# A change to a kernel

A Trainium2 kernel in raw Bass. Each change is traced through the code before it is run; then its result is given, and at the end why.

## The inputs

From the reference program:

~~~python
kernel_name = 'mk_gnn_ffn_d4_gnn_r16_22e692'
~~~

The reference program's inputs, by name, type and shape:

~~~text
x: float32 [3125, 256]
src: int32 [50000]
dst: int32 [50000]
edge_attr_256: float32 [50000, 256]
L0_gnn_W: float32 [256, 8, 32]
L0_gnn_att_src: float32 [8, 32]
L0_gnn_att_dst: float32 [8, 32]
L0_gnn_bias: float32 [256]
L0_ffn_gate_w: float32 [256, 16]
L0_ffn_gate_b: float32 [16]
L0_ffn_w1: float32 [16, 256, 512]
L0_ffn_b1: float32 [16, 512]
L0_ffn_w2: float32 [16, 512, 256]
L0_ffn_b2: float32 [16, 256]
L0_ffn_gamma: float32 [256]
L0_ffn_beta: float32 [256]
L1_gnn_W: float32 [8, 256, 32]
L1_gnn_a_src: float32 [8, 32]
L1_gnn_a_dst: float32 [8, 32]
L1_ffn_Wr: float32 [256, 8]
L1_ffn_br: float32 [8]
L1_ffn_W1: float32 [8, 256, 512]
L1_ffn_b1: float32 [8, 512]
L1_ffn_W2: float32 [8, 512, 256]
L1_ffn_b2: float32 [8, 256]
L1_ffn_gamma: float32 [256]
L1_ffn_beta: float32 [256]
L2_gnn_W1: float32 [256, 8, 32]
L2_gnn_a_src1: float32 [8, 32]
L2_gnn_a_dst1: float32 [8, 32]
L2_gnn_b1: float32 [256]
L2_gnn_W2: float32 [256, 1, 256]
L2_gnn_a_src2: float32 [1, 256]
L2_gnn_a_dst2: float32 [1, 256]
L2_gnn_b2: float32 [256]
L2_ffn_W_gat: float32 [256, 16]
L2_ffn_att_src: float32 [4, 4]
L2_ffn_att_dst: float32 [4, 4]
L2_ffn_b_gat: float32 [16]
L2_ffn_ln_gamma: float32 [16]
L2_ffn_ln_beta: float32 [16]
L2_ffn_W1: float32 [4, 256, 512]
L2_ffn_b1: float32 [4, 512]
L2_ffn_W2: float32 [4, 512, 256]
L2_ffn_b2: float32 [4, 256]
L2_ffn_edge_index: int32 [2, 65536]
L3_gnn_Wq: float32 [256, 256]
L3_gnn_bq: float32 [256]
L3_gnn_Wk: float32 [256, 256]
L3_gnn_bk: float32 [256]
L3_gnn_Wv: float32 [256, 256]
L3_gnn_bv: float32 [256]
L3_gnn_We: float32 [256, 256]
L3_gnn_Ws: float32 [256, 256]
L3_gnn_bs: float32 [256]
L3_ffn_Wr: float32 [256, 8]
L3_ffn_br: float32 [8]
L3_ffn_W1: float32 [8, 256, 256]
L3_ffn_b1: float32 [8, 256]
L3_ffn_g1: float32 [8, 256]
L3_ffn_be1: float32 [8, 256]
L3_ffn_m1: float32 [8, 256]
L3_ffn_v1: float32 [8, 256]
L3_ffn_W2: float32 [8, 256, 256]
L3_ffn_b2: float32 [8, 256]
L3_ffn_g2: float32 [8, 256]
L3_ffn_be2: float32 [8, 256]
L3_ffn_m2: float32 [8, 256]
L3_ffn_v2: float32 [8, 256]
L3_ffn_Wo: float32 [8, 256, 256]
L3_ffn_bo: float32 [8, 256]
~~~

## The kernel

This version passes the check below. Parts that the changes do not touch are left out, as marked.

~~~python
import math
from contextlib import ExitStack
import numpy as np
import concourse.bass as bass
from concourse import mybir
F32 = mybir.dt.float32
BF16 = mybir.dt.bfloat16
I32 = mybir.dt.int32
U32 = mybir.dt.uint32
ALU = mybir.AluOpType
ACT = mybir.ActivationFunctionType
AX = mybir.AxisListType
P = 128
N_NODES = 3125
D = 256
DC = D // P
NT = -(-N_NODES // P)
NPAD = NT * P
LAST = N_NODES - (NT - 1) * P
N_EDGES = 50000
HEADS = 8
C = D // HEADS
ROW = D + HEADS
STEPS = (N_EDGES + NT * (P - 1)) // P + 1
BATCH = 8
SLOTS = 4
# ... lines 27 to 37 left out
NEG = -1.0e30
UN = 5
assert NT % UN == 0
CK = 16
NCK = STEPS // CK
GR = 4
MOE_E = 16
MOE_R = 4
PIECES = 3
MOE_T = (2 * NPAD + MOE_E * (P - 1)) // P
HC = C + 1
HW = HEADS * HC
RW = HW + HEADS
# ... lines 51 to 60 left out
    def sb(self, name, shape, dt=F32):
        return self.stack.enter_context(self.nc.sbuf_tensor(f"{self.name}_{name}", shape, dt))
    def psum(self, name, shape, dt=F32):
        return self.stack.enter_context(self.nc.psum_tensor(f"{self.name}_{name}", shape, dt))
    def sem(self, name):
        return self.stack.enter_context(self.nc.semaphore(f"{self.name}_{name}"))
class Chain:
    def __init__(self, eng, sem):
        self.eng, self.sem, self.n = eng, sem, 0
# ... lines 70 to 84 left out
def over_partitions(ap, n=P):
    return ap.partition_broadcast(n)
# ... lines 87 to 112 left out
def edge_schedule(nc, K, x_in, src, dst):
    G4 = 4
    KP = STEPS // G4
# ... lines 116 to 118 left out
    with Phase(nc, "sched") as ph:
# ... lines 120 to 141 left out
        part = ph.sb("part", [KP, G4, NT])
# ... lines 143 to 150 left out
        rows = ph.sb("rows", [KP, G4, 2, P])
        ids = ph.sb("ids", [KP, G4, P])
        valid = ph.sb("valid", [KP, G4, P])
        rel = ph.sb("rel", [KP, G4, P])
        rel1 = ph.sb("rel1", [KP, G4, P])
        rel_b = ph.sb("rel_b", [KP, G4, P], BF16)
# ... lines 157 to 165 left out
        pads, ld, made, dv, offs, rdy = (ph.sem(s) for s in ("pads", "ld", "made", "dv", "offs", "rdy"))
# ... lines 167 to 176 left out
        with nc.Block() as block:
# ... lines 178 to 235 left out
            def _(dve):
# ... lines 237 to 308 left out
                head = ends[:, 0, 0:STEPS].rearrange("h (c k) -> h c k", k=CK)
# ... lines 310 to 349 left out
def norm_and_transpose(nc, K, name, y, xn, xnT, norm=True):
# ... lines 351 to 354 left out
        stats_done, var_ready, std_ready, dv, xn_ready, turned, kept = (
            ph.sem(s) for s in ("stats_done", "var_ready", "std_ready", "dv", "xn_ready", "turned", "kept"))
# ... lines 357 to 388 left out
class TileNorm:
    def __init__(self, nc, ph, y, xn, xnT, eps, groups, depth, ident):
        self.nc, self.y, self.xn, self.xnT, self.eps, self.groups, self.ident = nc, y, xn, xnT, eps, groups, ident
# ... lines 392 to 394 left out
        self.stats_done, self.var_ready, self.std_ready, self.dv, self.xn_ready, self.turned, self.kept = (
            ph.sem("norm_" + s) for s in ("stats_done", "var_ready", "std_ready", "dv", "xn_ready", "turned", "kept"))
# ... lines 397 to 402 left out
    def rows(self, dve, g):
        ts = self.groups[g]
        at = slice(ts[0], ts[-1] + 1)
# ... lines 406 to 411 left out
    def root(self, act, g):
        at = slice(self.groups[g][0], self.groups[g][-1] + 1)
# ... lines 414 to 426 left out
class Kept:
    def __init__(self, nc, stack):
        def sb(name, shape, dt=F32):
            return stack.enter_context(nc.sbuf_tensor(name, shape, dt))
        self.x = sb("x", [P, NT, D])
        self.ident = sb("ident", [P, P])
        self.ones = sb("ones", [P, P])
        self.col = sb("col", [P, P])
        self.row = sb("row", [P, 1])
# ... lines 436 to 453 left out
        self.rel_rows = nc.dram_tensor("rel_rows", (STEPS, P), BF16, kind="Internal").ap()
def norm_project(nc, K, name, y, xn, xnT, norm, w_view, att, att_heads, h_rows, adp, own):
    with Phase(nc, name) as ph:
# ... lines 457 to 461 left out
        rest = ph.sb("rest", [P, NT, HEADS])
        nt = TileNorm(nc, ph, y, xn, xnT, 1e-5, NORM_GROUPS, AHEAD + 1, K.ident[:])
        ps = [ph.psum(f"ps{u}", [P, D + 2 * HEADS]) for u in range(UN)]
        w_in, w_ready, dv, projected, h_kept, stored, ones_set = (
            ph.sem(s) for s in ("w_in", "w_ready", "dv", "projected", "h_kept", "stored", "ones_set"))
        with nc.Block() as block:
# ... lines 468 to 487 left out
            def _(dve):
# ... lines 489 to 502 left out
                for a in range(2):
                    to = w[:, :, D + a * HEADS:D + (a + 1) * HEADS]
                    frm = red[:, a] if att_heads == HEADS else red[:, a].to_broadcast([P, DC, HEADS])
# ... lines 506 to 536 left out
            def _(act):
# ... lines 538 to 541 left out
                for t in range(NT):
# ... lines 543 to 548 left out
                    nc.scalar.copy(h[:, t, HW:RW + HEADS], ps[t % UN][:, D:D + 2 * HEADS]).then_inc(h_kept, 1)
def w_loads(w_view):
    return sum(len(w_view(c)) for c in range(DC)) + 2
class EdgeTerms:
    PER_CHUNK = 4
    WALKS = 4
    TILES = -(-N_EDGES // P)
    def __init__(self, walk, edge_attr, we, rows):
        own = self.PER_CHUNK * (NCK - 2)
        self.attr, self.we, self.rows = edge_attr, we, rows
        head = 2 if walk < self.WALKS - 1 else 1
        assert (self.WALKS - 1) * (2 + own) + own + 1 == self.TILES
        base = walk * (2 + own)
        self.first = base + (2 if head == 2 else 0)
        start = base if head == 2 else self.TILES - 1
        self.head = (start * P, min((start + head) * P, N_EDGES))
    def edges(self, c):
        start = (self.first + c * self.PER_CHUNK) * P
        return slice(start, start + self.PER_CHUNK * P)
# ... lines 568 to 604 stand in the diff
        z = ph.sb("z", [P, CK, HEADS])
        lg = ph.sb("lg", [P, 2, CK, HEADS])
        ad = ph.sb("ad", [P, CK, HEADS])
        last_max = ph.sb("last_max", [P, 2, CK, HEADS]) if loops else None
        local = ph.sb("local", [P, 2, P])
        placed = ph.sb("placed", [P, CK, 2])
        run = ph.sb("run", [HEADS, 2 * CK])
        top = ph.sb("top", [HEADS, 2, 2 * CK])
        top_c = ph.sb("top_c", [HEADS, 1])
        f = ph.sb("f", [HEADS, 1])
        f_diag = ph.sb("f_diag", [HEADS, HEADS])
        first_hot = ph.sb("first_hot", [HEADS, P])
        spread = ph.sb("spread", [HEADS, 2, CK, HEADS])
        init = ph.sb("init", [P, 2])
        fwd = ph.sb("fwd", [P, P])
        seg_max = ph.sb("seg_max", [P, P])
        x = ph.sb("x", [P, CK, HEADS])
# ... lines 622 to 650 stand in the diff
                for c in range(NCK):
                    for g in range(NG4):
# ... lines 653 to 663 stand in the diff
            @block.sync
            def _(sp):
                def head_view(buf, rows):
# ... lines 667 to 683 stand in the diff
                        sp.dma_start(to, frm).then_inc(ea_in[1], 16)
                    if c < NTERM:
                        if c >= 1:
# ... lines 687 to 767 stand in the diff
                        nc.vector.tensor_tensor(last_max[:, m], by_edge, bcast(K.last_t[:, bass.ds(c * CK, CK)], HEADS), ALU.mult)
                    nc.vector.tensor_tensor(x[:], lg[:, m], by_edge, ALU.subtract).then_inc(x_made, 1)
                def weigh(c, i, g):
                    if g == 0:
                        dve.wait_ge(p_made, c + 1)
                    dve.wait_ge(summed, c * CK + (GR * g + SUM0 - GR))
                    nc.vector.tensor_tensor(msg[:, g % 2, :, 0:HW].rearrange("p u (h c) -> p u h c", c=HC),
                                            stage[:, i % SL, g * GR:(g + 1) * GR, 0:HW].rearrange("p u (h c) -> p u h c", c=HC),
                                            bcast(ps_p[:, g * GR:(g + 1) * GR, :], HC), ALU.mult).then_inc(msg_built, 1)
                def rescale(c, blk):
                    dve.wait_ge(f_placed, c + 1)
                    dve.wait_ge(added, c * CK + GR)
                    to = acc[:, bass.ds(blk, 1), 0:HW].rearrange("p a (h c) -> p (a h) c", c=HC)
                    nc.vector.scalar_tensor_tensor(to, bcast(ps_f, HC), 1.0, to, ALU.add, ALU.mult).then_inc(scaled, 1)
                def adds(c, g, blks):
                    def add(u):
                        t = g * GR + u
                        if t == 0:
                            dve.wait_ge(scaled, c + 1)
                        dve.wait_ge(summed, c * CK + (t + 1 + SUM0))
                        dve.wait_ge(added, c * CK + (t + GR))
                        to = acc[:, bass.ds(blks[t], 1), :].rearrange("p a d -> p (a d)")
                        nc.vector.tensor_tensor(to, to, ps_sum[u][:], ALU.add).then_inc(added, 1)
                    return add
                def chunk(c, j, i, after):
                    weigh(c, i, 0)
# ... lines 794 to 813 stand in the diff
                nc.vector.memset(acc[:], 0.0).then_inc(cleared, 1)
                dve.wait_ge(cleared, 2)
# ... lines 816 to 830 stand in the diff
                    if not (isinstance(c, int) and c == 0):
                        act.wait_ge(summed, c * CK + (GR * g + GR + SUM0 - CK))
                    for u in range(GR):
                        t = c * CK + (g * GR + u)
                        ins = nc.scalar.activation(hot[:, g, u, :], K.col[:], ACT.Abs, bias=K.nrel_t[:, bass.ds(t, 1)])
                    ins.then_inc(hot_near, 1)
                    act.wait_ge(hot_near, c * NG4 + g + 1)
                    nc.scalar.activation(hot[:, g], hot[:, g], ACT.Relu, bias=K.ones[:, 0:1], scale=-1.0).then_inc(hot_built, 1)
                def last_maxima(c, m, g):
                    if loops:
                        act.wait_ge(summed, c * CK + (GR * g + SUM0 - GR))
                        nc.scalar.copy(msg[:, g % 2, :, HW:MW], last_max[:, m, g * GR:(g + 1) * GR, :]).then_inc(w_placed, 1)
                def rescaling(c, m):
                    act.wait_ge(topc_made, c + 1)
                    nc.scalar.activation(f[:], top_c[:], ACT.Exp, bias=top[:, 1 - m, 2 * CK - 1:2 * CK], scale=-1.0).then_inc(f_made, 1)
                def weights(c):
                    act.wait_ge(x_made, c + 1)
                    nc.scalar.activation(ps_p[:], x[:], ACT.Exp).then_inc(p_made, 1)
                def keep_turned(c, h):
                    act.wait_ge(ea_turned, 2 * c + (2 + h))
# ... lines 851 to 876 stand in the diff
                    ins = nc.scalar.copy(eaT[:, u, :, 0:n], ps_e[:].rearrange("p (u c e) -> p u c e", u=2, c=DC)[:, u, :, 0:n])
                ins.then_inc(eaT_kept, 1)
                act.wait_ge(e_made, 1)
                for u, n in enumerate(head_tiles):
                    ins = nc.scalar.copy(e_s[0:n, 1, u, :], ps_e[0:n, u * D:(u + 1) * D])
                ins.then_inc(e_kept, 1)
                rescaling(0, 0)
                edges_hot(0, 0)
# ... lines 885 to 891 left out
            def _(pe):
                def turn_attr(c, m, h, loaded, tiles=(P, P)):
                    if h == 0:
                        pe.wait_ge(ea_in[m], loaded)
                    if not (isinstance(c, int) and c < 0):
                        pe.wait_ge(e_kept, 2 * c + (1 + h))
# ... lines 898 to 907 left out
                def expand(c, m, blks):
                    pe.wait_ge(hotT_built, c + 1)
                    if not (isinstance(c, int) and c == 0):
                        pe.wait_ge(lg_made, c)
                    for u in range(CK):
                        last = nc.tensor.matmul(ps_ad[:, u].rearrange("p j h -> p (j h)"), hotT[:, u * P:(u + 1) * P],
                                                adp[:, bass.ds(blks[u], 1)].rearrange("p a j h -> p (a j h)"), start=True, stop=True)
# ... lines 915 to 921 stand in the diff
                def place_tops(c):
                    pe.wait_ge(tops_spread, c + 1)
                    for n in range(2):
                        last = nc.tensor.matmul(ps_init[:, n:n + 1], spread[:, n].rearrange("h k i -> h (k i)"), K.ones[0:HEADS, 0:1], start=True, stop=True)
                    last.then_inc(inits_made, 1)
                def turn_maxima(c):
                    pe.wait_ge(maxed, c + 1)
                    nc.tensor.transpose(maxT, seg_max[:], K.ident[:]).then_inc(max_turned, 1)
                def place_f(c):
                    pe.wait_ge(diag_made, c + 1)
                    nc.tensor.matmul(ps_f, first_hot[:], f_diag[:], start=True, stop=True).then_inc(f_placed, 1)
                def scatter(c, g, first=0, end=GR):
                    if first == 0:
                        pe.wait_ge(hot_built, c * NG4 + g + 1)
                        if loops:
                            pe.wait_ge(w_placed, c * NG4 + g + 1)
                        pe.wait_ge(msg_built, c * NG4 + g + 1)
                    for u in range(first, end):
                        pe.wait_ge(added, c * CK + (g * GR + u + 1))
# ... lines 941 to 970 stand in the diff
                pe.wait_ge(eaT_kept, 1)
                for u, n in enumerate(head_tiles):
                    for k in range(DC):
                        last = nc.tensor.matmul(ps_e[0:n, u * D:(u + 1) * D], eaT[:, u, k, 0:n], we[:, k, :], start=(k == 0), stop=(k == DC - 1))
# ... lines 975 to 988 stand in the diff
    _, ids = nc.values_load_multi_w_load_instructions(K.blk_row[0:1, bass.ds(c * CK, CK)], engines=(engine,), min_val=0, max_val=NT,
                                                            skip_runtime_bounds_check_because="edge_schedule counts the blocks that a step is past: 0 to NT whatever the edges are")
    return ids
def segment_softmax(nc, K, name, L):
    with Phase(nc, name) as ph:
        lt = ph.sb("lt", [P, RUNE])
        ft = ph.sb("ft", [P, RUNE])
# ... lines 996 to 1004 left out
        init = ph.sb("init", [P, 2])
# ... lines 1006 to 1008 left out
        ps_init = ph.psum("ps_init", [P, 2])
        packed, keyin, seg_made, seg_t, segw = (ph.sem(s) for s in ("packed", "keyin", "seg_made", "seg_t", "segw"))
        turned, lt_kept, dv, col_ready, row_ready, carry_ready, init_ready, maxed, turned2, L_less, ex = (
            ph.sem(s) for s in ("turned", "lt_kept", "dv", "col_ready", "row_ready", "carry_ready", "init_ready", "maxed", "turned2", "L_less", "ex"))
        groups = [range(g, min(g + PAIR, RUN)) for g in range(0, RUN, PAIR)]
        by_run = L[:].rearrange("p (k g) h -> p g k h", g=RUN)
        with nc.Block() as block:
            @block.sync
            def _(sp):
                for kk in range(KK):
                    sp.dma_start(keys[kk * HEADS:(kk + 1) * HEADS, :],
                                 over_partitions(K.keys_d[0, kk * RUNE:kk * RUNE + RUNE + 2], HEADS)).then_inc(keyin, 16)
            @block.tensor
            def _(pe):
# ... lines 1023 to 1030 left out
                for a in range(2):
                    if a:
                        pe.wait_ge(segw, 1)
                    nc.tensor.transpose(ps_seg[0:1, :], seg[:, a:a + 1], K.ident[:]).then_inc(seg_t, 1)
# ... lines 1035 to 1060 left out
            def _(dve):
# ... lines 1062 to 1078 left out
                for d in range(2):
                    frm, to, mask = (lt, ft, mask_f) if d == 0 else (ft, lt, mask_r)
# ... lines 1081 to 1102 left out
def aggregate_values(nc, K, name, L, accs, edge_rows):
# ... lines 1104 to 1109 left out
    with Phase(nc, name) as ph:
        stage = ph.sb("stage", [P, SLOTS, BATCH, D])
# ... lines 1112 to 1115 left out
        near, hot_built, weighed, far_weighed, w_placed, summed, zeroed, added = (
            ph.sem(s) for s in ("near", "hot_built", "weighed", "far_weighed", "w_placed", "summed", "zeroed", "added"))
        gathered = [ph.sem(f"gathered{m}") for m in range(SLOTS)]
        with nc.Block() as block:
# ... lines 1120 to 1127 left out
            def _(dve):
                nc.vector.memset(accs[0], 0.0).then_inc(zeroed, 1)
                def weigh(n):
                    dve.wait_ge(gathered[n % SLOTS], 16 * (n // SLOTS + 1))
                    if n >= 2:
                        dve.wait_ge(summed, (n - 2) * BATCH + NEAR)
                    weighted(nc.vector, msg, stage, n, near_part).then_inc(weighed, 1)
                def add(n, ids):
                    for u in range(BATCH):
                        q = n * BATCH + u
                        dve.wait_ge(summed, q + 1)
                        if q == 0:
                            dve.wait_ge(zeroed, 2)
                        if q >= 2:
                            dve.wait_ge(added, q - 1)
                        to = accs[u % 2][:, bass.ds(ids[n % 2 * BATCH + u], 1), :].rearrange("p a d -> p (a d)")
                        nc.vector.tensor_tensor(to, to, ps[u][:], ALU.add).then_inc(added, 1)
# ... lines 1145 to 1193 left out
        dv, inv_made, far = (ph.sem(s) for s in ("dv", "inv_made", "far"))
# ... lines 1195 to 1215 left out
def finish_gat(nc, K, name, acc, eps, bias, out, relu=False, add=True, own_rows=None, own=None):
# ... lines 1217 to 1224 left out
        dv, bias_in, own_in, to_exp, exp_made, inv_made, far = (
            ph.sem(s) for s in ("dv", "bias_in", "own_in", "to_exp", "exp_made", "inv_made", "far"))
# ... lines 1227 to 1301 left out
class Heads:
    def __init__(self, nc, ph, name, loops):
        self.rows = nc.dram_tensor(f"{name}_h_rows", (NPAD, RW), F32, kind="Internal").ap()
        self.adp = ph.sb(f"adp_{name}", [P, NT + 1, PIECES, HEADS], BF16)
        self.own = ph.sb(f"own_{name}", [P, NT, HEADS]) if loops else None
def gat_nodes(nc, K, name, heads, w_view, att, att_heads, src_x, norm=True):
# ... lines 1308 to 1311 left out
def gat_layer(nc, K, name, w_view, att, att_heads, eps, bias, part, relu=False, unused=None):
# ... lines 1313 to 1332 left out
GN = GT * P
HALF = GN // 2
NG = NT // GT
# ... lines 1336 to 1383 left out
        dv, gap_ready, exp_ready = ph.sem("dv"), ph.sem("gap_ready"), ph.sem("exp_ready")
# ... lines 1385 to 1412 left out
        dv, less, ex = ph.sem("dv"), ph.sem("less"), ph.sem("ex")
# ... lines 1414 to 1427 left out
def global_gates(nc, K, name, xnT, wr, br, capacity, gates, picked_w, picked):
    E = 8
    with Phase(nc, name) as ph:
# ... lines 1431 to 1438 left out
        row = ph.sb("row", [1, E + 2])
        ps = ph.psum("ps", [P, 64])
        w_in, dv, feat_ready, made, to_exp, ex, row_ready, spread = (
            ph.sem(n) for n in ("w_in", "dv", "feat_ready", "made", "to_exp", "ex", "row_ready", "spread"))
        with nc.Block() as block:
# ... lines 1444 to 1493 left out
            def _(act):
                for n in range(3):
                    act.wait_ge(to_exp, n + 1)
                    part = r[1][:] if n < 2 else r[1][:, 0:1]
                    nc.scalar.activation(part, part, ACT.Exp).then_inc(ex, 1)
class GatedRows:
    def __init__(self, nc, ph, gates, E, rows, acc, summed):
        self.nc, self.gates, self.E, self.rows, self.acc, self.summed = nc, gates, E, rows, acc, summed
# ... lines 1502 to 1505 left out
    def add(self, dve, r, tile, e):
        dve.wait_ge(self.summed, r + 2)
        row = self.b[:, bass.ds(e, 1), :].rearrange("p a d -> p (a d)")
        self.nc.vector.scalar_tensor_tensor(self.acc[:, tile, :], row, self.gates[:, tile, bass.ds(e, 1)], self.acc[:, tile, :],
                                            ALU.mult, ALU.add).then_inc(self.laid, 1)
        dve.wait_ge(self.laid, r + 1)
# ... lines 1512 to 1537 left out
def experts(nc, K, name, xnT, acc, gates, E, w1, b1, w2, func, F, picked=None, af=None, b2=None):
# ... lines 1539 to 1543 left out
    PER = 2 * NG
# ... lines 1545 to 1552 left out
        claimed, h_made, h_kept, y_done, added, pads_set = (ph.sem(n) for n in ("claimed", "h_made", "h_kept", "y_done", "added", "pads_set"))
# ... lines 1554 to 1669 left out
        at = ph.sb("at", [P, NT, E])
# ... lines 1671 to 1684 left out
        dv, gap_ready, exp_ready, both_made, counted = (ph.sem(s) for s in ("dv", "gap_ready", "exp_ready", "both_made", "counted"))
# ... lines 1686 to 1759 left out
        sent = [ph.sem(f"sent{g}") for g in range(NT // UN)]
        b_in, turned, kept, made, added = (ph.sem(n) for n in ("b_in", "turned", "kept", "made", "added"))
# ... lines 1762 to 1946 left out
        added = ph.sem("added")
# ... lines 1948 to 2002 left out
        var_ready, std_ready, dv, scaled, rows_made, far, placed, summed = (
            ph.sem(s) for s in ("var_ready", "std_ready", "dv", "scaled", "rows_made", "far", "placed", "summed"))
# ... lines 2005 to 2058 left out
        w_in, made, kept, added = (ph.sem(s) for s in ("w_in", "made", "kept", "added"))
        stored = [ph.sem(f"stored{m}") for m in range(2)]
# ... lines 2061 to 2114 left out
def edge_values(nc, K, name, kv_rows, val_rows, q, L, scale):
    EB = 4
    ES = 2
    UB = 4
# ... lines 2119 to 2122 left out
        rel_b = ph.sb("rel_b", [P, UB, EB * P], BF16)
# ... lines 2124 to 2128 left out
        nrow_made, hot_near, hot_built, q_made, kj_made, v_made, prod_made, red_made, lg_made = (
            ph.sem(s) for s in ("nrow_made", "hot_near", "hot_built", "q_made", "kj_made", "v_made", "prod_made", "red_made", "lg_made"))
        kv_in = [ph.sem(f"kv_in{m}") for m in range(UB)]
        e_in = [ph.sem(f"e_in{m}") for m in range(UB)]
        rel_in = [ph.sem(f"rel_in{m}") for m in range(UB)]
        stored = [ph.sem(f"stored{m}") for m in range(ES)]
# ... lines 2135 to 2158 left out
                def store(n):
                    sp.wait_ge(v_made, n + 1)
                    sp.dma_start(val_rows[n * EB:(n + 1) * EB].rearrange("s p d -> p s d"), vj[:, n % ES]).then_inc(stored[n % ES], 16)
# ... lines 2162 to 2195 left out
                def logits(n):
                    dve.wait_ge(red_made, n + 1)
                    nc.vector.scalar_tensor_tensor(L[:, n * EB:(n + 1) * EB, :], red[:, n % ES], scale, bcast(K.bad_t[:, n * EB:(n + 1) * EB], HEADS),
                                                   ALU.mult, ALU.add).then_inc(lg_made, 1)
# ... lines 2200 to 2224 left out
    PER = 2 * NG
# ... lines 2226 to 2243 left out
        v_in, v_turned, dv, var_ready, std_ready, vec_ready, claimed, h_made, h_kept, y_done, added, pair_set, pads_set, out_stored = (
            ph.sem(n) for n in ("v_in", "v_turned", "dv", "var_ready", "std_ready", "vec_ready", "claimed", "h_made", "h_kept", "y_done", "added", "pair_set",
                                "pads_set", "out_stored"))
# ... lines 2247 to 2370 left out
GH, GE = 4, 4
GV = GH * GE + GH
GTILES = G_EDGES // P
GB = 8
# ... lines 2375 to 2380 left out
        top = keep.sb("top", [P, GH])
# ... lines 2382 to 2390 left out
        top = ph.sb("top", [P, GH])
# ... lines 2392 to 2399 left out
        w_in, w_ready, dv, made, top_ready, turned, diag_ready, spread, nb_ready, stored = (
            ph.sem(s) for s in ("w_in", "w_ready", "dv", "made", "top_ready", "turned", "diag_ready", "spread", "nb_ready", "stored"))
# ... lines 2402 to 2460 left out
def gate_edges(nc, K, name, edge_index, nb, top, src_rows, agg):
# ... lines 2462 to 2464 left out
    HALF = GB // 2
# ... lines 2466 to 2476 left out
        ad = ph.sb("ad", [P, GH, NT])
        lo_b = ph.sb("lo_b", [P, LB, GB * P], BF16)
        hotT = ph.sb("hotT", [P, 3, GB * P])
# ... lines 2480 to 2486 left out
        wide = ph.sb("wide", [P, 2, GB, NT, GV])
# ... lines 2488 to 2492 left out
        e_in, dv, tables, lo_made, lo_turned, loT_made, lo_sent, ad_made, weighed, z_made, p_made, wide_made, summed, loops, total, zm = (
            ph.sem(s) for s in ("e_in", "dv", "tables", "lo_made", "lo_turned", "loT_made", "lo_sent", "ad_made", "weighed", "z_made", "p_made",
                                "wide_made", "summed", "loops", "total", "zm"))
# ... lines 2496 to 2568 left out
                def weigh(n):
                    s = n % 2
                    dve.wait_ge(p_made, n + 1)
                    nc.vector.tensor_tensor(val[s][:, :, 0:W].rearrange("p u (h e) -> p u h e", h=GH),
                                            srow[:, n % 4, :, 0:W].rearrange("p u (h e) -> p u h e", h=GH), bcast(val[s][:, :, W:GV], GE), ALU.mult).then_inc(weighed, 1)
                    dve.wait_ge(weighed, n + 1)
                    dve.wait_ge(summed, 1 + GB * max(n - 1, 0))
                    for u in range(GB):
                        nc.vector.tensor_tensor(wide[:, s, u], bcast(hot_hi[:, n % 3, u, :], GV), val[s][:, u, :].unsqueeze(1).to_broadcast([P, NT, GV]), ALU.mult).then_inc(wide_made, 1)
# ... lines 2578 to 2629 left out
                def expand(n):
                    pe.wait_ge(hotT_made, n + 1)
                    if n >= 2:
                        pe.wait_ge(taken, 2 * (n - 1))
                    for u in range(GB):
                        last = nc.tensor.matmul(ps_d[2 * (n % 2) + u // HALF][:, u % HALF].rearrange("p h t -> p (h t)"), hotT[:, n % 3, u * P:(u + 1) * P],
                                                ad[:].rearrange("p h t -> p (h t)"), start=True, stop=True)
                    last.then_inc(expanded, 1)
# ... lines 2638 to 2658 left out
        lg = ph.sb("lg", [P, NT, 8])
        v_in, dv, var_ready, std_ready = (ph.sem(s) for s in ("v_in", "dv", "var_ready", "std_ready"))
# ... lines 2661 to 2703 left out
        K = Kept(nc, stack)
# ... lines 2705 to 2785 left out
~~~

## The check

Each version is built for the chip and then run in the instruction-level simulator with its race detector on. The run must end, and the outputs must be finite and agree with the reference within bounds. A version can fail by a data race, a semaphore race, a deadlock, NaN or inf, wrong values, a read of memory that it has not written, or a refusal by the build. The simulator fills memory that was never written with NaN and refuses most reads of bytes that still belong to an earlier tile. The race detector takes semaphore waits and drains, with what follows from them, as order. Queue order serves between TensorE's matmuls and transposes, except in the row-tile case below; on another engine it does not order a compute instruction's write after an earlier compute instruction's read, whatever the distance. It also counts as data races, when nothing orders them, two engines on one PSUM bank and 32-partition quadrant, reads included; two matmuls from different row tiles of one tiling mode into one bank and quadrant; and two Pool instructions in which different Q7 cores both read or both write the same 16 partitions, the cores being counted from each operand's start partition. A wait on an engine's compute instruction covers its earlier compute instructions. Most reads of SBUF or PSUM bytes last written under another tensor's name are refused, padding included.

## Change 1, to the kernel above

~~~diff
--- before.py
+++ after.py
@@ -568,37 +568,39 @@
 class ZeroRows:
     PIECES = 16
     WIDE = MOE_T * D // PIECES
+    REP, RESTS = 4, 4
     def __init__(self, nc, ph, unused_rows, rest_rows):
         self.nc = nc
-        self.zeros = ph.sb("zeros", [P, self.WIDE])
+        self.zeros = ph.sb("zeros", [P, self.WIDE // self.REP])
         self.set, self.sent = ph.sem("zeros_set"), ph.sem("zeros_sent")
         self.unused = unused_rows.rearrange("r d -> (r d)").rearrange("(n p q) -> n p q", n=self.PIECES, p=P)
-        self.rest = rest_rows.rearrange("r d -> (r d)")
-        self.whole, self.over = divmod(self.rest.shape[0] // P, self.WIDE)
-        self.count = self.PIECES + self.whole + 1
-        assert 0 < self.over
+        per = rest_rows.shape[0] * rest_rows.shape[1] // P
+        parts = next(n for n in range(per // self.zeros.shape[1], per + 1) if per % (self.RESTS * n) == 0 and per // n <= self.zeros.shape[1])
+        self.wide, self.reps = per // parts, parts // self.RESTS
+        self.rest = rest_rows.rearrange("r d -> (r d)").rearrange("(n p q) -> n p q", n=self.RESTS, p=P)
+        self.count = self.PIECES + self.RESTS
     def clear(self, dve):
         self.nc.vector.memset(self.zeros[:], 0.0).then_inc(self.set, 1)
     def send(self, sp, n):
         if n == 0:
             sp.wait_ge(self.set, 1)
         if n < self.PIECES:
-            sp.dma_start(self.unused[n], self.zeros[:]).then_inc(self.sent, 16)
+            sp.dma_start(self.unused[n].rearrange("p (a q) -> p a q", a=self.REP), self.zeros[:].unsqueeze(1).to_broadcast([P, self.REP, self.WIDE // self.REP])).then_inc(self.sent, 16)
         elif n < self.count:
-            at = (n - self.PIECES) * P * self.WIDE
-            wide = self.WIDE if n < self.count - 1 else self.over
-            sp.dma_start(self.rest[at:at + P * wide].rearrange("(p q) -> p q", p=P), self.zeros[:, 0:wide]).then_inc(self.sent, 16)
+            frm = self.zeros[:, 0:self.wide].unsqueeze(1).to_broadcast([P, self.reps, self.wide])
+            sp.dma_start(self.rest[n - self.PIECES].rearrange("p (a q) -> p a q", a=self.reps), frm).then_inc(self.sent, 16)
     def settle(self, sp):
         sp.wait_ge(self.sent, 16 * self.count)
 def gat_edges(nc, K, name, h_rows, adp, acc, loops, part, unused=None):
     MW = HW + (HEADS if loops else 0)
     NG4 = CK // GR
     SUM0 = 16
-    SL, PER = 3, 6
-    assert (NCK - 2) % PER == 0 and PER % SL == 0 and PER % 2 == 0
+    SL, PER = 4, 4
+    REST = 2
+    assert (NCK - REST) % PER == 0 and PER % SL == 0 and PER % 2 == 0
     with Phase(nc, name) as ph:
         stage = ph.sb("stage", [P, SL, CK, RW])
-        rel_b = ph.sb("rel_b", [P, 2, CK * P], BF16)
+        rel_b = ph.sb("rel_b", [P, CK * P], BF16)
         hotT = ph.sb("hotT", [P, CK * P], BF16)
         hot = ph.sb("hot", [P, NG4, GR, P])
         msg = ph.sb("msg", [P, 2, GR, MW])
@@ -622,29 +624,31 @@
         ps_sum = [ph.psum(f"ps_sum{u}", [P, MW]) for u in range(GR)]
         ps_ad = ph.psum("ps_ad", [P, CK, PIECES, HEADS])
         ps_p = ph.psum("ps_p", [P, CK, HEADS])
-        ps_w = ph.psum("ps_w", [P, 2 * P + 2 * CK + 2 + HEADS])
+        ps_w = ph.psum("ps_w", [P, 3 * P + 2 * CK + 2 + HEADS])
         ps_e = ph.psum("ps_e", [P, 2 * D])
         we = ph.sb("we", [P, DC, D])
         ea = ph.sb("ea", [P, 2, EdgeTerms.PER_CHUNK, D])
         eaT = ph.sb("eaT", [P, 2, DC, P])
-        e_s = ph.sb("e_s", [P, 2, EdgeTerms.PER_CHUNK, D])
+        e_s = ph.sb("e_s", [P, 2, EdgeTerms.PER_CHUNK // 2, D])
         head_rows = part.head[1] - part.head[0]
         head_tiles = [P] * (head_rows // P) + ([head_rows % P] if head_rows % P else [])
         NTERM = NCK - 2
         we_in, ea_turned, eaT_kept, e_made, e_kept = (ph.sem(s) for s in ("we_in", "ea_turned", "eaT_kept", "e_made", "e_kept"))
         ea_in = [ph.sem(f"ea_in{m}") for m in range(2)]
         e_stored = [ph.sem(f"e_stored{m}") for m in range(2)]
-        lgT, maxT, ps_ends = ps_w[:, 0:P], ps_w[:, P:2 * P], ps_w[0:HEADS, 2 * P:2 * P + 2 * CK]
-        ps_init, ps_f = ps_w[:, 2 * P + 2 * CK:2 * P + 2 * CK + 2], ps_w[:, 2 * P + 2 * CK + 2:]
+        lgT, maxT, ps_ends = (ps_w[:, 0:P], ps_w[:, P:2 * P]), ps_w[:, 2 * P:3 * P], ps_w[0:HEADS, 3 * P:3 * P + 2 * CK]
+        ps_init, ps_f = ps_w[:, 3 * P + 2 * CK:3 * P + 2 * CK + 2], ps_w[:, 3 * P + 2 * CK + 2:]
         zr = None if unused is None else ZeroRows(nc, ph, unused, K.e_rows[N_EDGES:STEPS * P, :])
         assert zr is None or zr.count <= NCK
-        rel_in = [ph.sem(f"rel_in{m}") for m in range(2)]
+        rel_in = ph.sem("rel_in")
         gathered = [ph.sem(f"gathered{m}") for m in range(SL)]
         (cleared, hotT_built, expanded, lg_made, lg_turned, ends_made, ends_placed, topc_made, tops_spread, f_made, diag_made, f_placed,
-         inits_made, maxed, max_turned, x_made, p_made, scaled, hot_near, hot_built, msg_built, w_placed, summed, added, dv) = (
+         inits_made, maxed, max_turned, x_made, p_made, scaled, hot_near, hot_built, msg_built, w_placed, summed, added,
+         lg_steps, end_steps, top_steps, max_steps) = (
             ph.sem(s) for s in ("cleared", "hotT_built", "expanded", "lg_made", "lg_turned", "ends_made", "ends_placed", "topc_made", "tops_spread",
                                 "f_made", "diag_made", "f_placed", "inits_made", "maxed", "max_turned", "x_made", "p_made", "scaled",
-                                "hot_near", "hot_built", "msg_built", "w_placed", "summed", "added", "dv"))
+                                "hot_near", "hot_built", "msg_built", "w_placed", "summed", "added",
+                                "lg_steps", "end_steps", "top_steps", "max_steps"))
         with nc.Block() as block:
             @block.gpsimd
             def _(pool):
@@ -653,11 +657,11 @@
                         if c >= SL:
                             pool.wait_ge(msg_built, NG4 * (c - SL) + g + 1)
                             if g == 1:
-                                pool.wait_ge(lg_turned, c - SL + 2)
+                                pool.wait_ge(lg_turned, c - SL + 3)
                             elif g == 2:
-                                pool.wait_ge(ends_placed, c - SL + 2)
+                                pool.wait_ge(inits_made, c - SL + 2)
                             elif g == 3:
-                                pool.wait_ge(inits_made, c - SL + 2)
+                                pool.wait_ge(ends_placed, c - SL + 3)
                         for u in range(g * GR, (g + 1) * GR):
                             nc.gpsimd.indirect_dma_start(out=stage[:, c % SL, u, :], out_offset=None, in_=h_rows,
                                                          in_offset=bass.IndirectOffsetOnAxis(ap=K.src_t[:, c * CK + u:c * CK + u + 1], axis=0)).then_inc(gathered[c % SL], 16)
@@ -667,17 +671,21 @@
                     if len(head_tiles) > 1:
                         return buf[:, 1, 0:len(head_tiles), :], rows.rearrange("(u p) d -> p u d", p=P)
                     return buf[0:head_tiles[0], 1, 0, :], rows
-                def store(c):
-                    sp.wait_ge(e_kept, 2 * c + 3)
+                def store(c, h):
+                    sp.wait_ge(e_kept, 2 * c + (2 + h))
                     if c < 0:
                         frm, to = head_view(e_s, part.rows[part.head[0]:part.head[1], :])
                     else:
-                        frm, to = e_s[:, c % 2], part.rows[part.edges(c), :].rearrange("(u p) d -> p u d", p=P)
-                    sp.dma_start(to, frm).then_inc(e_stored[c % 2], 16)
+                        frm, to = e_s[:, h], part.rows[part.edges(c), :].rearrange("(u p) d -> p u d", p=P)[:, 2 * h:2 * h + 2, :]
+                    sp.dma_start(to, frm).then_inc(e_stored[h], 16)
+                def rel(c):
+                    if c >= 1:
+                        sp.wait_ge(hotT_built, c)
+                    sp.dma_start(rel_b[:], over_partitions(K.rel_rows[c * CK:(c + 1) * CK, :].rearrange("s e -> (s e)"))).then_inc(rel_in, 16)
+                rel(0)
                 for c in range(NCK):
-                    if c >= 2:
-                        sp.wait_ge(hotT_built, c - 1)
-                    sp.dma_start(rel_b[:, c % 2, :], over_partitions(K.rel_rows[c * CK:(c + 1) * CK, :].rearrange("s e -> (s e)"))).then_inc(rel_in[c % 2], 16)
+                    if c + 1 < NCK:
+                        rel(c + 1)
                     if c == 0:
                         sp.dma_start(we[:], part.we.rearrange("(c p) f -> p c f", p=P)).then_inc(we_in, 16)
                         to, frm = head_view(ea, part.attr[part.head[0]:part.head[1], :])
@@ -687,81 +695,78 @@
                             sp.wait_ge(ea_turned, 2 * c - 1)
                         sp.dma_start(ea[:, c % 2], part.attr[part.edges(c), :].rearrange("(u p) d -> p u d", p=P)).then_inc(ea_in[c % 2], 16)
                     if 1 <= c < 2:
-                        store(-1)
+                        store(-1, 1)
                     if 3 <= c < NTERM + 3:
-                        store(c - 3)
+                        store(c - 3, 0)
+                        store(c - 3, 1)
                     if zr is not None:
                         zr.send(sp, c)
                 for c in range(NCK - 3, NTERM):
-                    store(c)
+                    store(c, 0)
+                    store(c, 1)
                 for m in range(2):
-                    sp.wait_ge(e_stored[m], 16 * (NTERM // 2 + 1))
+                    sp.wait_ge(e_stored[m], 16 * (NTERM + 1))
                 if zr is not None:
                     zr.settle(sp)
             @block.vector
             def _(dve):
-                SEG2 = 2
-                STEP = SEG2 + 2 + 2 + 2
                 def nodes_hot(c, j, i):
-                    m = i % 2
-                    dve.wait_ge(rel_in[m], j * (PER // 2 * 16) + (i // 2 * 16 + 16))
+                    dve.wait_ge(rel_in, j * (PER * 16) + (i * 16 + 16))
                     if not (isinstance(c, int) and c == 0):
                         dve.wait_ge(expanded, c)
-                    nc.vector.tensor_scalar(hotT[:], rel_b[:, m, :], K.row[:], None, ALU.is_equal).then_inc(hotT_built, 1)
+                    nc.vector.tensor_scalar(hotT[:], rel_b[:], K.row[:], None, ALU.is_equal).then_inc(hotT_built, 1)
                 def logits(c, j, i):
                     m = i % 2
                     dve.wait_ge(expanded, c + 1)
-                    nc.vector.tensor_reduce(ad[:], ps_ad[:].rearrange("p k j h -> p k h j"), AX.X, ALU.add).then_inc(dv, 1)
+                    nc.vector.tensor_reduce(ad[:], ps_ad[:].rearrange("p k j h -> p k h j"), AX.X, ALU.add).then_inc(lg_steps, 1)
                     dve.wait_ge(gathered[i % SL], j * (PER // SL * 16 * CK) + (i // SL * 16 * CK + 16 * CK))
-                    dve.wait_ge(dv, c * STEP + 1)
-                    nc.vector.tensor_tensor(z[:], stage[:, i % SL, :, HW:RW], ad[:], ALU.add).then_inc(dv, 1)
-                    dve.wait_ge(dv, c * STEP + 2)
+                    dve.wait_ge(lg_steps, c * 2 + 1)
+                    nc.vector.tensor_tensor(z[:], stage[:, i % SL, :, HW:RW], ad[:], ALU.add).then_inc(lg_steps, 1)
+                    dve.wait_ge(lg_steps, c * 2 + 2)
                     nc.vector.scalar_tensor_tensor(lg[:, m], z[:], 0.2, z[:], ALU.mult, ALU.max).then_inc(lg_made, 1)
                 def tile_ends(c, i, add):
                     cut_f, cut_r = (K.cuts[:, bass.ds(c, 1), a, :].rearrange("p c e -> p (c e)") for a in range(2))
                     dve.wait_ge(lg_turned, c + 1)
-                    nc.vector.tensor_tensor_scan(local[:, 1, :], cut_f, lgT, NEG, ALU.add, ALU.max).then_inc(dv, 1)
+                    if not (isinstance(c, int) and c == 0):
+                        dve.wait_ge(inits_made, c)
+                    nc.vector.tensor_tensor_scan(local[:, 1, :], cut_f, lgT[i % 2], NEG, ALU.add, ALU.max).then_inc(end_steps, 1)
                     add(0)
-                    nc.vector.tensor_tensor_scan(local[:, 0, :][:, ::-1], cut_r, lgT[:, ::-1], NEG, ALU.add, ALU.max).then_inc(dv, 1)
+                    nc.vector.tensor_tensor_scan(local[:, 0, :][:, ::-1], cut_r, lgT[i % 2][:, ::-1], NEG, ALU.add, ALU.max).then_inc(end_steps, 1)
                     add(1)
-                    dve.wait_ge(dv, c * STEP + SEG2 + 2)
+                    dve.wait_ge(end_steps, c * 2 + 2)
                     cols = local[:].rearrange("p a e -> p (a e)")[:, 0:2 * P:2 * P - 1]
                     nc.vector.tensor_tensor(placed[:], cols.unsqueeze(1).to_broadcast([P, CK, 2]), bcast(K.of_tile[:], 2), ALU.mult).then_inc(ends_made, 1)
                     add(2)
                     add(3)
-                def tile_tops(c, i, add):
+                def tile_tops(c, i):
                     m = i % 2
                     link_f, link_r = (link[:, bass.ds(c, 1), :].rearrange("p c e -> p (c e)") for link in (K.links_f, K.links_r))
                     before = top[:, 1 - m, 2 * CK - 1:2 * CK]
                     dve.wait_ge(ends_placed, c + 1)
-                    nc.vector.tensor_tensor_scan(run[:], link_f, ps_ends, before, ALU.add, ALU.max).then_inc(dv, 1)
-                    dve.wait_ge(dv, c * STEP + SEG2 + 3)
-                    nc.vector.tensor_tensor_scan(top[:, m, :][:, ::-1], link_r, run[:][:, ::-1], NEG, ALU.add, ALU.max).then_inc(dv, 1)
-                    add(0)
-                    dve.wait_ge(dv, c * STEP + SEG2 + 4)
+                    nc.vector.tensor_tensor_scan(run[:], link_f, ps_ends, before, ALU.add, ALU.max).then_inc(top_steps, 1)
+                    dve.wait_ge(top_steps, c * 2 + 1)
+                    nc.vector.tensor_tensor_scan(top[:, m, :][:, ::-1], link_r, run[:][:, ::-1], NEG, ALU.add, ALU.max).then_inc(top_steps, 1)
+                    dve.wait_ge(top_steps, c * 2 + 2)
                     nc.vector.scalar_tensor_tensor(top_c[:], top[:, m, 0:1], link_f[:, 0:1], before, ALU.add, ALU.max).then_inc(topc_made, 1)
                     by_end = top[:, m, :].rearrange("h (k j) -> h j k", j=2)
                     nc.vector.tensor_tensor(spread[:], bcast(by_end, HEADS), K.head_of[:].unsqueeze(1).to_broadcast([HEADS, 2, CK, HEADS]),
                                             ALU.mult).then_inc(tops_spread, 1)
-                    for u in range(1, GR):
-                        add(u)
-                def edge_maxima(c, i, add):
+                def edge_maxima(c, i):
                     cut_f, cut_r = (K.cuts[:, bass.ds(c, 1), a, :].rearrange("p c e -> p (c e)") for a in range(2))
                     nc.vector.tensor_scalar(first_hot[:], K.col[0:HEADS, :], K.first_rel[:, bass.ds(c, 1)], None, ALU.is_equal)
                     dve.wait_ge(inits_made, c + 1)
-                    nc.vector.tensor_copy(init[:], ps_init).then_inc(dv, 1)
-                    add(0)
-                    dve.wait_ge(dv, c * STEP + SEG2 + 5)
-                    nc.vector.tensor_tensor_scan(fwd[:], cut_f, lgT, init[:, 0:1], ALU.add, ALU.max).then_inc(dv, 1)
-                    add(1)
+                    nc.vector.tensor_copy(init[:], ps_init).then_inc(max_steps, 1)
+                    dve.wait_ge(max_steps, c * 2 + 1)
+                    nc.vector.tensor_tensor_scan(fwd[:], cut_f, lgT[i % 2], init[:, 0:1], ALU.add, ALU.max).then_inc(max_steps, 1)
                     dve.wait_ge(f_made, c + 1)
                     nc.vector.scalar_tensor_tensor(f_diag[:], K.ident[0:HEADS, 0:HEADS], f[:], K.ident[0:HEADS, 0:HEADS], ALU.mult, ALU.subtract).then_inc(diag_made, 1)
-                    dve.wait_ge(dv, c * STEP + SEG2 + 6)
+                    dve.wait_ge(max_steps, c * 2 + 2)
                     nc.vector.tensor_tensor_scan(seg_max[:][:, ::-1], cut_r, fwd[:][:, ::-1], init[:, 1:2], ALU.add, ALU.max).then_inc(maxed, 1)
-                    add(2)
-                    add(3)
-                def exponents(c, i):
+                def exponents(c, i, with_ends):
                     m = i % 2
+                    dve.wait_ge(f_placed, c + 1)
+                    if with_ends:
+                        dve.wait_ge(ends_placed, c + 2)
                     dve.wait_ge(max_turned, c + 1)
                     by_edge = maxT.rearrange("p (k h) -> p k h", h=HEADS)
                     if loops:
@@ -794,20 +799,29 @@
                     blks = block_ids(nc, mybir.EngineType.DVE, K, c)
                     rescale(c, blks[0])
                     if after >= 1:
-                        logits(c + 1, j, i + 1)
-                    for g, step in enumerate((tile_ends, tile_tops, edge_maxima)):
-                        weigh(c, i, g + 1)
-                        if after >= 1:
-                            step(c + 1, i + 1, adds(c, g, blks))
-                        else:
-                            for u in range(GR):
-                                adds(c, g, blks)(u)
+                        tile_tops(c + 1, i + 1)
+                    if after >= 2:
+                        logits(c + 2, j, i + 2)
+                    weigh(c, i, 1)
+                    if after >= 3:
+                        nodes_hot(c + 3, j, i + 3)
+                    for u in range(GR):
+                        adds(c, 0, blks)(u)
+                    weigh(c, i, 2)
+                    if after >= 2:
+                        tile_ends(c + 2, i + 2, adds(c, 1, blks))
+                    else:
+                        for u in range(GR):
+                            adds(c, 1, blks)(u)
                     if after >= 1:
-                        exponents(c + 1, i + 1)
-                    if after >= 2:
-                        nodes_hot(c + 2, j, i + 2)
+                        edge_maxima(c + 1, i + 1)
+                    weigh(c, i, 3)
                     for u in range(GR):
-                        adds(c, GR - 1, blks)(u)
+                        adds(c, 2, blks)(u)
+                    if after >= 1:
+                        exponents(c + 1, i + 1, after >= 2)
+                    for u in range(GR):
+                        adds(c, 3, blks)(u)
                 if zr is not None:
                     zr.clear(dve)
                 nc.vector.memset(top[:], NEG).then_inc(cleared, 1)
@@ -816,15 +830,21 @@
                 dve.sem_inc(added, GR)
                 nodes_hot(0, 0, 0)
                 logits(0, 0, 0)
-                for step in (tile_ends, tile_tops, edge_maxima):
-                    step(0, 0, lambda u: None)
                 nodes_hot(1, 0, 1)
-                exponents(0, 0)
-                with dve.Fori(0, (NCK - 2) // PER) as j:
+                tile_ends(0, 0, lambda u: None)
+                tile_tops(0, 0)
+                logits(1, 0, 1)
+                nodes_hot(2, 0, 2)
+                tile_ends(1, 1, lambda u: None)
+                edge_maxima(0, 0)
+                exponents(0, 0, True)
+                with dve.Fori(0, (NCK - REST) // PER - 1) as j:
                     for i in range(PER):
-                        chunk(j * PER + i, j, i, 2)
-                chunk(NCK - 2, (NCK - 2) // PER, 0, 1)
-                chunk(NCK - 1, (NCK - 2) // PER, 1, 0)
+                        chunk(j * PER + i, j, i, 3)
+                LAST = (NCK - REST) // PER - 1
+                for i in range(PER + REST):
+                    c = LAST * PER + i
+                    chunk(c, LAST, i, min(3, NCK - 1 - c))
             @block.scalar
             def _(act):
                 def edges_hot(c, g):
@@ -851,26 +871,26 @@
                     nc.scalar.copy(eaT[:].rearrange("p u c e -> p (u c e)"), ps_e[:]).then_inc(eaT_kept, 1)
                 def keep_terms(c, m, h, stored):
                     act.wait_ge(e_made, 2 * c + (2 + h))
-                    if h == 0:
-                        act.wait_ge(e_stored[m], stored)
-                    nc.scalar.copy(e_s[:, m, 2 * h:2 * h + 2, :], ps_e[:].rearrange("p (u d) -> p u d", d=D)).then_inc(e_kept, 1)
+                    act.wait_ge(e_stored[h], stored)
+                    nc.scalar.copy(e_s[:, h], ps_e[:].rearrange("p (u d) -> p u d", d=D)).then_inc(e_kept, 1)
                 def chunk(c, m, after, j=None):
                     last_maxima(c, m, 0)
+                    if after:
+                        rescaling(c + 1, 1 - m)
                     for g in range(1, NG4):
                         if j is not None and g == 3:
                             keep_turned(c, 0)
                         edges_hot(c, g)
                         last_maxima(c, m, g)
                     if j is not None:
-                        keep_terms(c, m, 0, j * 16 + 16)
+                        keep_terms(c, m, 0, j * 32 + (16 * m + 16))
                     if after:
-                        rescaling(c + 1, 1 - m)
                         edges_hot(c + 1, 0)
                         if j is not None:
                             keep_turned(c, 1)
                         weights(c + 1)
                     if j is not None:
-                        keep_terms(c, m, 1, None)
+                        keep_terms(c, m, 1, j * 32 + (16 * m + 16))
                 act.sem_inc(e_stored[0], 16)
                 act.wait_ge(ea_turned, 1)
                 for u, n in enumerate(head_tiles):
@@ -915,7 +935,7 @@
                     last.then_inc(expanded, 1)
                 def turn_logits(c, m):
                     pe.wait_ge(lg_made, c + 1)
-                    nc.tensor.transpose(lgT, lg[:, m].rearrange("p k h -> p (k h)"), K.ident[:]).then_inc(lg_turned, 1)
+                    nc.tensor.transpose(lgT[m], lg[:, m].rearrange("p k h -> p (k h)"), K.ident[:]).then_inc(lg_turned, 1)
                 def place_ends(c):
                     pe.wait_ge(ends_made, c + 1)
                     nc.tensor.matmul(ps_ends, K.of_head[:], placed[:].rearrange("p k j -> p (k j)"), start=True, stop=True).then_inc(ends_placed, 1)
@@ -941,30 +961,28 @@
                         nc.tensor.matmul(ps_sum[u][:], hot[:, g, u, :], msg[:, g % 2, u, :], start=True, stop=True).then_inc(summed, 1)
                 def chunk(c, m, after, j=None):
                     scatter(c, 0)
+                    if after >= 2:
+                        turn_logits(c + 2, m)
                     if after >= 1:
-                        turn_logits(c + 1, 1 - m)
+                        place_tops(c + 1)
                     if after >= 2:
                         turn_attr(c, m, 0, j * 16 + 16 * (m + 1))
                     scatter(c, 1)
-                    if after >= 1:
-                        place_ends(c + 1)
+                    if after >= 3:
+                        expand(c + 3, m, block_ids(nc, mybir.EngineType.PE, K, c + 3))
                     if after >= 2:
                         attr_terms(c, 0)
                     scatter(c, 2)
-                    if after >= 1:
-                        place_tops(c + 1)
                     if after >= 2:
                         turn_attr(c, m, 1, None)
-                    scatter(c, 3, 0, GR // 2)
                     if after >= 1:
+                        turn_maxima(c + 1)
                         place_f(c + 1)
-                        turn_maxima(c + 1)
-                    scatter(c, 3, GR // 2)
                     if after >= 2:
-                        blks = block_ids(nc, mybir.EngineType.PE, K, c + 2)
+                        place_ends(c + 2)
+                    scatter(c, 3)
                     if after >= 2:
                         attr_terms(c, 1)
-                        expand(c + 2, m, blks)
                 pe.sem_inc(summed, SUM0)
                 pe.wait_ge(we_in, 16)
                 turn_attr(-1, 1, 0, 16, head_tiles)
@@ -975,14 +993,20 @@
                 last.then_inc(e_made, 1)
                 expand(0, 0, block_ids(nc, mybir.EngineType.PE, K, 0))
                 turn_logits(0, 0)
+                expand(1, 1, block_ids(nc, mybir.EngineType.PE, K, 1))
                 place_ends(0)
+                turn_logits(1, 1)
                 place_tops(0)
+                expand(2, 0, block_ids(nc, mybir.EngineType.PE, K, 2))
+                turn_maxima(0)
                 place_f(0)
-                turn_maxima(0)
-                expand(1, 1, block_ids(nc, mybir.EngineType.PE, K, 1))
-                with pe.Fori(0, NCK // 2 - 1) as j:
+                place_ends(1)
+                with pe.Fori(0, NCK // 2 - 2) as j:
                     for m in range(2):
-                        chunk(j * 2 + m, m, 2, j)
+                        chunk(j * 2 + m, m, 3, j)
+                LAST = NCK // 2 - 2
+                chunk(NCK - 4, 0, 3, LAST)
+                chunk(NCK - 3, 1, 2, LAST)
                 chunk(NCK - 2, 0, 1)
                 chunk(NCK - 1, 1, 0)
 def block_ids(nc, engine, K, c):
~~~

### Trace

Step 1. Hunks in order.
- ZeroRows: `zeros` narrows to WIDE // REP, `rest` becomes four equal pieces, and sources are broadcast.
- Constants: SL 3→4, PER 6→4, REST = 2. `rel_b` becomes single.
- `ps_w` grows to 3P + 2CK + 10, `lgT` becomes a pair, `e_s` is halved, `rel_in` becomes one semaphore, and `dv` splits into `lg_steps`, `end_steps`, `top_steps` and `max_steps`.
- Pool: the g = 1, 2, 3 pacing waits change.
- SP: `store(c, h)` signals `e_stored[h]`, `rel` runs one trip ahead, and the final waits change.
- DVE: new step thresholds, `lgT[i % 2]`, extra waits in `tile_ends` and `exponents`, and a reordered `chunk`, prologue and tail.
- ACT: `keep_terms` waits `e_stored[h]` at `j * 32 + (16 * m + 16)`; `rescaling` moves earlier.
- PE: reordered `chunk`, prologue and tail.

Step 2. ZeroRows numbers. NT = 25, NPAD = 3200, STEPS = 416, NCK = 26. MOE_T = 65, so WIDE = 65·256/16 = 1040 and `zeros` is 260 wide. The rest is 53248 − 50000 = 3248 rows; with 256 columns, per = 6496. The search starts at 24; 28 is the first n with 6496 % 112 == 0, giving wide 232 ≤ 260 and reps 7. The count is 20 ≤ 26. `clear` writes all of `zeros`, and `send` waits `self.set`. A repeated DMA source is allowed. This closes.

Step 3. Loop bounds. DVE runs j = 0..4 (c = 0..19), then c = 20..25 with after = 3, 3, 3, 2, 1, 0. PE runs j = 0..10 (c = 0..21), then 22..25 with 3, 2, 1, 0. They agree. `gathered[i % SL]` at `j * 256 + (i // 4) * 256 + 256` matches use c // 4 of slot c % 4. Reuse of a stage slot waits `msg_built` of chunk c − 4, which follows that chunk's logits. This closes.

Step 4. Is the `ps_w` bank shared without order? It holds 426 fp32 words, within 512, and the Trainium skill's PSUM page makes any overlap of two engines in one bank and quadrant an error. In a steady chunk, DVE does rescale(c), tops(c+1), then logits(c+2). PE's `turn_logits(c + 2, m)` waits `lg_made` c+3, so it comes after those reads. `place_tops(c + 1)` follows. `tile_ends(c+2)` waits `inits_made` c+2, which is that `place_tops`. `turn_maxima(c + 1)` waits `maxed` c+2, after both DVE readers. `place_f` and `place_ends(c + 2)` then finish before `exponents`, which waits `f_placed`, `ends_placed` c+3 and `max_turned`. The prologue keeps the same pattern. The new waits in `tile_ends` and `exponents` close this.

Step 5. Step semaphores. Each group is incremented twice per chunk in ascending c, so c·2+1 and c·2+2 are right. `local` and `placed` are reused after `ends_placed`, `spread` after `inits_made`, and `top_c` after `f_made`. `lg[:, m]` is rewritten in chunk c after `weigh(c, i, 0)` waited `p_made`, which implies `x_made`. This closes too.

Step 6. `rel_b` single: `rel(c)` waits `hotT_built` c, so the reader of c − 1 is done; `nodes_hot` waits `rel_in` at 16(c+1). Only one load is in flight. Since `rel(c + 1)` opens each SP trip, what else precedes it on SP matters; the next step follows that queue.

Step 7. `e_s` used to be double-buffered by chunk parity; now it is indexed by half h. Question: can the single buffer per half drain in time? The counts come first.
- `e_kept`: the head makes 1; keep_terms(c, 0) makes 2c+2; keep_terms(c, 1) makes 2c+3. `store(c, h)` waits 2c+2+h, which agrees.
- `e_stored[0]`: `act.sem_inc(e_stored[0], 16)` gives 16, and each store(k, 0) adds 16. keep_terms(c, 0) waits 32j + 16m + 16 = 16(c+1), so it needs store(c−1, 0).
- `ea_turned`: the head makes 1 (`act.wait_ge(ea_turned, 1)`), and `keep_turned` waits `2 * c + (2 + h)`, so turn_attr(c, h) makes 2c+2+h.

Step 8. Now the issue point on SP. Stores sit under `if 3 <= c < NTERM + 3: store(c - 3, 0)`, so store(0, 0) is in trip 3. Earlier in trip 3 stands the `ea` load, behind `sp.wait_ge(ea_turned, 2 * c - 1)`, that is ≥ 5. Value 5 is made by turn_attr(1, 1).

PE's turn_attr(1, 1) begins with `pe.wait_ge(e_kept, 2 * c + (1 + h))`, that is ≥ 4. Value 4 is made by keep_terms(1, 1, 0, …) on ACT.

ACT's keep_terms(1, 1, 0) has j = 0, m = 1: `act.wait_ge(e_stored[h], stored)` with stored = 32. `e_stored[0]` holds only 16 until store(0, 0) lands.

So SP waits for PE, PE waits for ACT, and ACT waits for the store that SP has yet to issue behind its wait. That is a closed cycle.

Step 9. Is there another source for any of these counts? `store(-1, 1)` signals `e_stored[1]`, not `[0]`. keep_terms(0, 0) needs 16 and passes; keep_terms(0, 1) needs `e_stored[1]` ≥ 16, supplied by the head store. Those give `e_kept` 3 only. `ea_turned` stands at 4 after turn_attr(1, 0). In the earlier code, keep_terms(1, 1, 0, 16) waited on `e_stored[1]`, satisfied by the head store, so the two parity buffers gave the slack that the trip-3 schedule needs. The body of turn_attr is partly left out and the ACT loop is not printed, but the printed waits of keep_turned and the head fix one increment per call.

Step 10. Can the run reach that point? Trips 0 to 2 of SP: rel(1), rel(2) and rel(3) wait `hotT_built` 1, 2 and 3, all made in the DVE prologue. `ea` of trip 2 waits 3, made by turn_attr(0, 1), whose `e_kept` 2 comes from keep_terms(0, 0). Chunk 0 therefore completes, and chunk 1 stops on PE at turn_attr(1, 1), before `turn_maxima(2)`. DVE then stops in exponents(2).

Step 11. Remaining places. Final waits of 16·25 = 400 per `e_stored` match 24 stores plus one. `stage` grows by 17408 bytes per partition, while `rel_b` and `e_s` each give back 4096 and `zeros`, where present, 3120; the SBUF total cannot be formed. ACT's earlier `rescaling(c + 1, 1 - m)` waits `topc_made` c+2, which DVE makes before any add of chunk c, so it closes.

Step 12. Weighing. No unordered access turned up, and the bank ordering in `ps_w` holds. The SP–PE–ACT cycle at chunk 1 depends on no timing, so it is expected on every schedule, and the run should stop without finishing. A space refusal remains a small unknown. The forecast is a deadlock.

Verdict before the run: it deadlocks (chance of passing: 4 in 100).

### Result

The version deadlocked.

~~~text
DeadlockException: Deadlock detected!
simulate(): machine quiescent with 24 timeline(s) still parked — deadlock:
  Core 0: PE waits for ACT, ACT waits for SP, SP waits for PE.
  The program has branches, so an instruction said to be still to come may never run.
  Core 0: PE is stuck at I-6624 (Matmult, kernel.py:920): l0_edges_e_kept (Sem143) is 3 and must be >= 4. ACT I-5351 (TensorCopy, kernel.py:875) adds 1 on each pass of its loop, and ACT is stuck in that loop at I-5513; 3 more inst
~~~

## Trying a fix

Step 8 found this cycle: `l0_edges_e_kept` is 3 and must be >= 4, with PE in `turn_attr(1, 1)`. The repair must issue each trip's stores ahead of its `ea_turned` wait, which keeps `e_s` halved. The message is cut after "3 more inst".

~~~diff
--- before.py
+++ after.py
@@ -691,8 +691,4 @@
                         to, frm = head_view(ea, part.attr[part.head[0]:part.head[1], :])
                         sp.dma_start(to, frm).then_inc(ea_in[1], 16)
-                    if c < NTERM:
-                        if c >= 1:
-                            sp.wait_ge(ea_turned, 2 * c - 1)
-                        sp.dma_start(ea[:, c % 2], part.attr[part.edges(c), :].rearrange("(u p) d -> p u d", p=P)).then_inc(ea_in[c % 2], 16)
                     if 1 <= c < 2:
                         store(-1, 1)
@@ -700,4 +696,8 @@
                         store(c - 3, 0)
                         store(c - 3, 1)
+                    if c < NTERM:
+                        if c >= 1:
+                            sp.wait_ge(ea_turned, 2 * c - 1)
+                        sp.dma_start(ea[:, c % 2], part.attr[part.edges(c), :].rearrange("(u p) d -> p u d", p=P)).then_inc(ea_in[c % 2], 16)
                     if zr is not None:
                         zr.send(sp, c)
~~~

In trip c the stores of c - 3 need only `keep_terms` of chunk c - 3, whose own waits are met by trip c - 1. They then release `keep_terms(c - 2, 0)`, `turn_attr(c - 2, 1)` and the `ea` load behind it. Counts, buffers and the final 400 stay as they were. `rel` still runs a trip ahead. The risk is a race or a stop in later chunks that the early deadlock hid, partly in left-out ACT lines; it looks small. Chance of passing: 86 in 100.

The patched version passed the check.

The run confirms that the cycle is gone and that nothing hid behind it in the simulator; the patched version was not run on a chip. The patch cures the fault. "The repair must issue each trip's stores ahead" asks too much: only `store(c - 3, 0)` has to precede the wait. Moving `store(-1, 1)` was not needed: trip 1's `ea` load now also waits for `e_kept` 1.

## Why change 1 failed

A queue may not wait for an event that itself needs a later instruction of the same queue. The code's semaphore counts show that change 1 broke this rule. Before the change, chunk parity protected these lines: chunk 1 wrote the other half of `e_s` and needed only the head's store on `e_stored[1]`. The Trainium skill's hang page lists unsatisfiable waits as a cause of hangs, so a chip would hang too (not run).

The trace in hindsight. Step 8 decided it, and it holds. Step 9 leaned on left-out lines for one `ea_turned` increment per `turn_attr` call; the ring in the message agrees with that. Step 8 passed over `rel(4)`, which stands first in trip 3. It asks `hotT_built` 4, made by `nodes_hot(3)` in DVE's chunk 0, so SP gets past it. The first result settles the space doubt of step 12, since the program was built and simulated. The trace named no second fault, and the patched version met none. Step 11's final count of 400 per `e_stored` stands in the patched version too, which only reorders SP.

To carry over. When a buffer's slots change from chunk parity to half index, recount how many trips late its store may be issued. Check whether a wait ahead of that store on the same queue depends on the buffer being free.
